# A change to a kernel

A Trainium2 kernel in raw Bass. Each change is traced through the code before it is run; then its result is given, and at the end why.

## The kernel

This version passes the check below. Parts that the changes do not touch are left out, as marked.

~~~python
import concourse.bass as bass
from concourse import mybir
from contextlib import ExitStack
F32 = mybir.dt.float32
F32R = mybir.dt.float32r
U8 = mybir.dt.uint8
I32 = mybir.dt.int32
ALU = mybir.AluOpType
ACT = mybir.ActivationFunctionType
AX = mybir.AxisListType
P = 128
B, N, D = 8, 2048, 128
T = N // P
W = B * D
# ... lines 15 to 17 left out
SKIP = 4
# ... lines 19 to 38 left out
def run_slots(eng, slot, n, head=2, tail=3):
    for t in range(head):
        slot(Tile(t))
    with eng.Fori(head // 2, (n - tail) // 2) as i:
        slot(Tile(0, i))
        slot(Tile(1, i))
    for t in range(n - tail, n):
        slot(Tile(t))
class Chain:
    def __init__(self, eng, sem, links):
        self.eng, self.sem, self.links = eng, sem, links
# ... lines 50 to 58 left out
class Program:
    def __init__(self, nc, ctx):
        self.nc, self.ctx, self.live = nc, ctx, []
    def sem(self, name):
        self.live.append(self.nc.alloc_semaphore(name))
        return self.live[-1]
# ... lines 65 to 67 left out
            def _(pool):
                for sem in self.live:
                    pool.sem_clear(sem)
        for sem in self.live:
            self.nc.release_semaphore(sem)
        self.live = []
    def sems(self, name, n=2):
        return [self.sem(f"{name}{k}") for k in range(n)]
    def sb(self, ctx, name, shape, dt=F32):
        return ctx.enter_context(self.nc.sbuf_tensor(name, shape, dt))
    def ps(self, ctx, name, shape):
        return ctx.enter_context(self.nc.psum_tensor(name, shape, F32))
class LayerNorm:
# ... lines 81 to 87 left out
        self.scale = prog.sb(ctx, f"{name}_scale", [P, blocks])
# ... lines 89 to 95 left out
    def vector(self, dve, t, x, later, part=None):
        lo, hi = part or (0, self.blocks)
# ... lines 98 to 123 left out
    def scalar(self, act, t, x, out, done, part=None):
        lo, hi = part or (0, self.blocks)
        if lo == 0:
            act.wait_ge(self.scaled, t + 1)
        for b in range(lo, hi):
            last = act.activation(out[:, b], x[:, b], ACT.Relu, bias=self.shift[:, b:b + 1],
                                  scale=self.scale[:, b:b + 1])
        if hi == self.blocks:
            last.then_inc(done, 1)
def prepare(prog, io, keep, x, adj, a_col, wc_t):
# ... lines 134 to 136 left out
    with ExitStack() as ctx:
        a_sb = prog.sb(ctx, "a_sb", [P, T, N])
        ident = keep["ident"]
# ... lines 140 to 143 left out
        x_in, h_out = prog.sems("px_in"), prog.sems("ph_out")
        ln_done = prog.sem("pln_done")
        with ExitStack() as c1:
# ... lines 147 to 149 left out
            spread = prog.sb(c1, "spread", [P, 2, P])
# ... lines 151 to 154 left out
            def _(pe):
                pe.wait_ge(wa_spread, 2)
                for k in range(2):
                    pe.matmul(pw[:, k], spread[:, k], wct[:, :], start=True, stop=True).then_inc(wa_summed, 1)
            @block.sync
            def _(sp):
                sp.dma_start(acol[:, :], a_col).then_inc(wa_in, 16)
                sp.dma_start(wct[:, :], wc_t).then_inc(wa_in, 16)
                for t in range(2):
                    sp.dma_start(xt[:, t], x_tiles[t]).then_inc(x_in[t], 16)
                for t in range(T):
                    sp.dma_start(a_sb[:, t], adj_tiles[t]).then_inc(a_loaded, 16)
            @block.gpsimd
            def _(pool):
                pool.memset(ident[:, :], 0.0).then_inc(id_set, 1)
                pool.memset(keep["ones"][:, :], 1.0).then_inc(id_set, 1)
                pool.wait_ge(id_set, 2)
                pool.affine_select(out=ident[:, :], in_=ident[:, :], compare_op=ALU.not_equal, fill=1.0,
                                   base=0, pattern=[[-1, P]], channel_multiplier=1).then_inc(id_set, 1)
            @block.vector
            def _(dve):
                dve.wait_ge(id_set, 2)
                dve.wait_ge(wa_in, 32)
                for k in range(2):
                    dve.tensor_scalar(spread[:, k], keep["ones"][:, 0:1].to_broadcast([P, P]), acol[:, k:k + 1],
                                      None, ALU.mult).then_inc(wa_spread, 1)
                dve.wait_ge(wa_summed, 2)
                dve.tensor_copy(keep["wa"][:, :, :], pw[:, :, :])
        with ExitStack() as c2:
            stage = prog.sb(c2, "stage", [P, 2, T, P])
            at = prog.sb(c2, "at", [P, 2, T, P])
# ... lines 186 to 190 left out
            pt = prog.ps(c2, "p_pt", [P, 2, HALF, P])
            pst = prog.ps(c2, "p_sum", [P, 512])
            staged = prog.sem("staged")
            turned = prog.sem("turned")
            copied = prog.sem("copied")
            added = prog.sem("added")
            normed = prog.sem("normed")
# ... lines 198 to 204 stand in the diff
            rs_turned, rs_copied, rs_out = prog.sem("rs_turned"), prog.sem("rs_copied"), prog.sem("rs_out")
            block = c2.enter_context(nc.Block())
            @block.sync
            def _(sp):
                def slot(t):
                    if t.within(0, T):
# ... lines 211 to 218 stand in the diff
                        sp.dma_start(io["mT"][t.n], mt[:, t.par]).then_inc(mask_out[t.par], 16)
                    if t.within(1, T + 1):
                        u = t - 1
                        sp.wait_ge(ln_done, u.n + 1)
                        sp.dma_start(io["h0"][u.n], ht[:, u.par]).then_inc(h_out[u.par], 16)
# ... lines 224 to 230 stand in the diff
            def _(act):
                def slot(t):
                    if t.within(0, T):
                        if t.within(2, T):
                            act.wait_ge(turned, t.n * 2 - 2)
                        act.wait_ge(a_loaded, 16 * T)
                        act.activation(stage[:, t.par].rearrange("p c j -> p (c j)"), a_sb[:, t.n],
                                       ACT.Copy, accum_out=sums[:, 1, bass.ds(t.n, 1)]).then_inc(staged, 1)
# ... lines 239 to 245 stand in the diff
                            for c in range(HALF):
                                k = h * HALF + c
                                last = act.activation(at[:, u.par, k], pt[:, h, c], ACT.Copy,
                                                      accum_out=part[:, u.par, k:k + 1])
                            last.then_inc(copied, 1)
                    if t.within(2, T + 2):
                        u = t - 2
                        if u.within(2, T):
                            act.wait_ge(h_out[u.par], u.pair * 16)
                        ln.scalar(act, u.n, xt[:, u.par], ht[:, u.par], ln_done)
                run_slots(act, slot, T + 2, 2, 4)
                act.wait_ge(rs_turned, 1)
                act.activation(keep["rsT"][0:T, :], pst[0:T, 0:P], ACT.Copy).then_inc(rs_copied, 1)
            @block.vector
            def _(dve):
                sym, row, dia, col = (sums[:, j] for j in range(4))
# ... lines 262 to 268 left out
                dve.tensor_reduce(dia, an[:, 0], AX.X, ALU.add).then_inc(ready, 1)
                def slot(t):
                    if t.within(0, T):
                        dve.wait_ge(copied, t.n * 2 + 2)
                        if t.within(2, T):
                            dve.wait_ge(an_out[t.par], t.pair * 16)
                        dve.tensor_tensor(an[:, t.par], at[:, t.par], a_sb[:, :, bass.ts(t.n, P)],
                                          ALU.add).then_inc(added, 1)
# ... lines 277 to 279 left out
                        if t.within(2, T):
                            dve.wait_ge(mask_out[t.par], t.pair * 16)
                        dve.tensor_scalar(mt[:, t.par], at[:, t.par], 0.0, None, ALU.not_equal).then_inc(masked, 1)
# ... lines 283 to 285 left out
                        dve.tensor_reduce(small[:, 0], an[:, t.par], AX.X, ALU.add).then_inc(totalled, 1)
                        dve.tensor_tensor(col, col, part[:, t.par], ALU.add).then_inc(totalled, 1)
                        dve.wait_ge(totalled, t.n * 3 + 2)
                        dve.tensor_tensor(sym, sym, small[:, 0], ALU.add).then_inc(totalled, 1)
# ... lines 290 to 295 left out
                dve.tensor_copy(keep["rs"][:, :], row)
# ... lines 297 to 299 left out
                dve.tensor_scalar(safe, positive, -1.0, 1.0, ALU.mult, ALU.add).then_inc(ready, 1)
                dve.tensor_tensor(small[:, 3], sym, positive, ALU.mult).then_inc(ready, 1)
                dve.wait_ge(ready, 6)
                dve.tensor_tensor(safe, safe, small[:, 3], ALU.add).then_inc(ready, 1)
                dve.scalar_tensor_tensor(deg, row, 1.0, col, ALU.add, ALU.add).then_inc(ready, 1)
                dve.wait_ge(ready, 8)
                dve.tensor_tensor(keep["deg3"][:, :], deg, dia, ALU.subtract).then_inc(ready, 1)
# ... lines 307 to 311 left out
            def _(pool):
                pool.memset(keep["halves"][:, :], -0.5).then_inc(powered, 1)
                pool.wait_ge(powered, 1)
                ln.pool_setup(pool)
                run_slots(pool, lambda t: ln.pool(pool, t.n, ln_done, t.within(1, T)), T, 2, 2)
                pool.wait_ge(ready, 9)
                pool.tensor_tensor(small[:, 3], small[:, 1], keep["halves"][:, :], ALU.pow).then_inc(powered, 1)
# ... lines 319 to 332 left out
def product(prog, io, keep, name, adj_d, h_in, weights, kind, x_in_d=None):
    nc = prog.nc
    scale = {"L0": keep["dinv"], "L3": keep["dinv3"]}.get(kind)
    uses_h = kind in ("L0", "L3")
    uses_x = kind == "L0"
    with ExitStack() as ctx:
        n_ = lambda s: f"{name}_{s}"
        g_hi = prog.sb(ctx, n_("g_hi"), [P, T, W], F32R)
        g_lo = prog.sb(ctx, n_("g_lo"), [P, T, W], F32R)
        a_raw = prog.sb(ctx, n_("a_raw"), [P, T, P])
        a_hi = prog.sb(ctx, n_("a_hi"), [P, 2, T, P], F32R)
        a_lo = prog.sb(ctx, n_("a_lo"), [P, 2, T, P], F32R)
        v = prog.sb(ctx, n_("v"), [P, B, D])
        ut = prog.sb(ctx, n_("ut"), [P, B, P])
# ... lines 347 to 349 left out
        wsb = prog.sb(ctx, n_("w"), [P, weights["w"].shape[1]])
        acc = prog.ps(ctx, n_("acc"), [P, 2, W])
# ... lines 352 to 356 left out
        ident = keep["ident"]
# ... lines 358 to 360 left out
        w_in = prog.sem(n_("w_in"))
        g_in = prog.sems(n_("g_in"), 4)
        g_high = prog.sem(n_("g_high"))
        g_low = prog.sem(n_("g_low"))
        a_in = prog.sem(n_("a_in"))
        a_high = prog.sem(n_("a_high"))
        a_low = prog.sem(n_("a_low"))
        h_in_s = prog.sems(n_("h_in"))
# ... lines 369 to 373 left out
        projected = prog.sem(n_("projected"))
        po_read = prog.sem(n_("po_read"))
# ... lines 376 to 378 left out
        h_out = prog.sem(n_("h_out"))
# ... lines 380 to 388 left out
            extra["brow"] = prog.sb(ctx, n_("brow"), [P, D])
            n_w = 2
        if kind == "L2b":
            extra["bcol"] = prog.sb(ctx, n_("bcol"), [P, 1])
            extra["rsrow"] = prog.sb(ctx, n_("rsrow"), [P, N])
            n_w = 3
        small = prog.sb(ctx, n_("small"), [P, 2, B])
        block = ctx.enter_context(nc.Block())
# ... lines 397 to 480 left out
            def _(pool):
                ln.pool_setup(pool)
                pool.tensor_tensor(keep["dinv3"][:, :], keep["deg3"][:, :], keep["halves"][:, :], ALU.pow)
                run_slots(pool, lambda t: ln.pool(pool, t.n, h_done, t.within(1, T)), T, 2, 2)
        @block.vector
        def _(dve):
# ... lines 487 to 518 left out
                    dve.tensor_scalar(v[:, :, :], v[:, :, :], keep["dinv3"][:, bass.ds(u.n, 1)], None,
                                      ALU.mult).then_inc(evacuated, 1)
                else:
                    dve.tensor_copy(v[:, :, :], a2).then_inc(evacuated, 1)
            def tail(u, part):
                if kind == "L0" and part == 1:
                    links.step(u.n)
                    dve.wait_ge(h_done, u.n + 1)
                    for j, col in ((0, keep["s1"]), (1, keep["s2"])):
                        wa = extra["wa"][:, j].unsqueeze(1).to_broadcast([P, B, D])
# ... lines 529 to 543 left out
                if kind in ("L2a", "L2b"):
# ... lines 545 to 547 left out
                    if kind == "L2a":
                        bias = extra["brow"][:, :].unsqueeze(1).to_broadcast([P, B, D])
                        s = keep["rs"][:, bass.ds(u.n, 1)]
                    else:
                        bias = extra["rsrow"][:, bass.ts(u.n, P)].unsqueeze(1).to_broadcast([P, B, P])
# ... lines 553 to 555 left out
                if kind == "L3":
                    for k in range(2):
# ... lines 558 to 564 left out
                        last.then_inc(po_read, 1)
# ... lines 566 to 576 left out
        def _(pe):
            pe.wait_ge(w_in, 16 * n_w)
            def main(t, s0, s1):
                if s0 == 0:
                    if t.within(2, T):
                        pe.wait_ge(evacuated, t.n - 1)
                    pe.wait_ge(a_low, t.n + 1)
                for s in range(s0, s1):
                    if t.i is None and t.off == 0:
                        pe.wait_ge(g_low, s + 1)
# ... lines 587 to 601 left out
            def project(u, k):
                pe.wait_ge(ut_ready, u.n + 1)
                if kind == "L3":
                    if k == 1 or u.within(1, T):
                        pe.wait_ge(po_read, u.n * 2 + k)
                elif u.within(1, T):
                    pe.wait_ge(x_done if kind == "L0" else h_done, u.n)
                if kind in ("L0", "L2a"):
                    for b in range(B):
                        last = pe.matmul(po[:, b], ut[:, b], wsb[:, :], start=True, stop=True)
                else:
                    for c in range(2):
                        last = pe.matmul(po[:, 4 * c:4 * c + 4], wsb[:, k * P:(k + 1) * P],
                                         ut[:, 4 * c:4 * c + 4], start=True, stop=True)
                last.then_inc(projected, 1)
            def slot(t):
                pieces = [(0, 5), (5, 11), (11, T)]
                for j, (s0, s1) in enumerate(pieces):
                    if t.within(0, T):
                        main(t, s0, s1)
                    if t.within(1, T + 1):
                        if j == 0:
                            turn(t - 1)
# ... lines 625 to 630 stand in the diff
        mT = prog.sb(ctx, "c_mT", [P, T, T, P], U8)
        wsb = prog.sb(ctx, "c_w", [P, D])
        bounds = prog.sb(ctx, "c_bounds", [P, 3, B])
        is_wide = prog.sb(ctx, "c_is_wide", [P, 1], I32)
        factors = prog.sb(ctx, "c_factors", [P, 3, B, T])
        w_in, mT_in = prog.sem("c_w_in"), prog.sem("c_mT_in")
        shared = dict(mT=mT, wsb=wsb, bounds=bounds, is_wide=is_wide, factors=factors, mT_in=mT_in, w_in=w_in)
        attention_ranges(prog, io, keep, weights, shared)
        attention_near(prog, io, keep, shared)
        attention_wide(prog, io, keep, shared)
def attention_ranges(prog, io, keep, weights, shared):
    nc = prog.nc
    bounds, factors = shared["bounds"], shared["factors"]
    with ExitStack() as ctx:
# ... lines 645 to 652 left out
        ps = prog.ps(ctx, "g_ps", [P, 3, 512])
# ... lines 654 to 657 left out
        ident = keep["ident"]
        block = ctx.enter_context(nc.Block())
        @block.sync
        def _(sp):
            sp.dma_start(shared["wsb"][:, :], weights).then_inc(shared["w_in"], 16)
            sp.wait_ge(s["s2_copied"], 1)
            sp.dma_start(io["s2row"], s2T[:, :]).then_inc(s["stored"], 16)
            sp.wait_ge(s["e_copied"], 1)
            sp.dma_start(io["erow"], erow[:, 1].rearrange("p b t -> p (b t)")).then_inc(s["stored"], 16)
            sp.wait_ge(s["stored"], 32)
        @block.gpsimd
        def _(pool):
            pool.memset(ones[:, :], 1.0).then_inc(s["ones_set"], 1)
        @block.scalar
        def _(act):
            for t in range(T):
                act.dma_start(shared["mT"][:, t], io["mT"][t]).then_inc(shared["mT_in"], 16)
            act.wait_ge(s["s2_turned"], 1)
            act.activation(s2T[:, :], ps[:, 0, 0:P], ACT.Copy).then_inc(s["s2_copied"], 1)
            act.wait_ge(s["drawn"], 3)
            act.activation(erow[:, 0], dist[:, 0], ACT.Exp).then_inc(s["e_ready"], 1)
            act.activation(factors[:, 0], dist[:, 1], ACT.Exp).then_inc(s["e_ready"], 1)
            act.activation(factors[:, 2], dist[:, 1], ACT.Exp, scale=ALPHA)
            act.wait_ge(s["e_turned"], 1)
            act.activation(erow[:, 1].rearrange("p b t -> p (b t)"), ps[:, 0, 0:P],
                           ACT.Copy).then_inc(s["e_copied"], 1)
        @block.tensor
        def _(pe):
            pe.transpose(ps[:, 0, 0:P], s2[:, :, :].rearrange("p b t -> p (b t)"),
                         ident[:, :]).then_inc(s["s2_turned"], 1)
            pe.wait_ge(s["ends_own"], 3)
            pe.transpose(ps[0:2 * B, 1, 0:P], ends[:, :, :].rearrange("p k b -> p (k b)"),
                         ident[:, :]).then_inc(s["ends_turned"], 1)
            pe.wait_ge(s["ones_set"], 1)
            pe.wait_ge(s["ends_own"], 5)
            pe.matmul(ps[:, 2, 0:2 * B], ones[:, :], apart[:, :], start=True, stop=True).then_inc(s["spread"], 1)
# ... lines 694 to 725 left out
def attention_near(prog, io, keep, shared):
    nc = prog.nc
    BANK = 3
    NBANK = -(-T // BANK)
    DEPTH = 4
    QUARTERS, QT = 4, T // 4
# ... lines 732 to 735 left out
    mT, factors, wsb = shared["mT"], shared["factors"], shared["wsb"]
    with ExitStack() as ctx:
        hb = prog.sb(ctx, "n_hb", [P, 2, T, D + 1])
        row = prog.sb(ctx, "n_row", [P, 2, N])
        cols = prog.sb(ctx, "n_cols", [P, 2, 3, T])
# ... lines 741 to 743 left out
        ut = prog.sb(ctx, "n_ut", [P, QT, P])
# ... lines 745 to 747 left out
        acc = prog.ps(ctx, "n_acc", [P, NBANK, 512])
        pq = prog.ps(ctx, "n_pq", [P, 2, 512])
        ln = LayerNorm(prog, ctx, "nln", T)
        ident = keep["ident"]
        sem, sems = (lambda s: prog.sem(f"n_{s}")), (lambda s: prog.sems(f"n_{s}"))
        ones_set, cols_set = sem("ones_set"), sem("cols_set")
        h_in, r_in = sems("h_in"), sems("r_in")
        raised, masked, used = sem("raised"), sem("masked"), sem("used")
        rec_own, normed = sem("rec_own"), sem("normed")
        u_turned, ut_ready, projected = sem("u_turned"), sem("ut_ready"), sem("projected")
        x_in, x_done, x_out = sem("x_in"), sem("x_done"), sem("x_out")
        h_done, h_out = sem("h_done"), sem("h_out")
        block = ctx.enter_context(nc.Block())
# ... lines 761 to 773 left out
                def store(b):
                    sp.wait_ge(x_done, b.n * QUARTERS + QUARTERS)
                    sp.dma_start(batch_view(io["x2"])[b.n], xt[:, :, :]).then_inc(x_out, 16)
                    sp.wait_ge(h_done, b.n + 1)
                    sp.dma_start(batch_view(io["h2"])[b.n], hn[:, :, :]).then_inc(h_out, 16)
# ... lines 779 to 793 left out
        def _(pool):
            with pool.If(wide_flag(pool, shared) == 0):
                ln.pool_setup(pool)
                pool.memset(hb[:, :, :, D:D + 1], 1.0).then_inc(ones_set, 1)
                run_slots(pool, lambda b: ln.pool(pool, b.n, h_done, b.within(1, B)), B, 2, 2)
# ... lines 799 to 903 left out
                def project(b, q):
                    pe.wait_ge(ut_ready, b.n * QUARTERS + q + 1)
                    if q or b.within(1, B):
                        pe.wait_ge(x_done, b.n * QUARTERS + q)
                    for c in range(QT):
                        last = pe.matmul(pq[:, 1, c * D:(c + 1) * D], ut[:, c], wsb[:, :], start=True, stop=True)
                    last.then_inc(projected, 1)
# ... lines 911 to 919 left out
def attention_wide(prog, io, keep, shared):
    nc = prog.nc
    BANK = 3
    NBANK = -(-T // BANK)
    QUARTERS, QT = 4, T // 4
# ... lines 925 to 927 left out
    mT, wsb, bounds = shared["mT"], shared["wsb"], shared["bounds"]
# ... lines 929 to 937 left out
        ut = prog.sb(ctx, "c_ut", [P, QT, P])
        xt = prog.sb(ctx, "c_xt", [P, T, D])
        hn = prog.sb(ctx, "c_hn", [P, T, D])
        cols = prog.sb(ctx, "c_cols", [P, 2, 2, T])
        mtmp = prog.sb(ctx, "c_mtmp", [P, 3, T])
        low = prog.sb(ctx, "c_low", [P, 2])
# ... lines 944 to 946 left out
        acc = prog.ps(ctx, "c_acc", [P, NBANK, 512])
        pq = prog.ps(ctx, "c_pq", [P, 2, 512])
        ln = LayerNorm(prog, ctx, "cln", T)
        ident = keep["ident"]
        sem, sems = (lambda s: prog.sem(f"c_{s}")), (lambda s: prog.sems(f"c_{s}"))
        ones_set, mrow_set, adj_in = sem("ones_set"), sem("mrow_set"), sems("adj_in")
        h_in, row_in = sems("h_in"), sem("row_in")
        max_own, maxed = sem("max_own"), sem("maxed")
        r_turned, r_copied, r_out, r_in = sem("r_turned"), sem("r_copied"), sem("r_out"), sems("r_in")
        z_ready, exped, masked, used = sem("z_ready"), sem("exped"), sem("masked"), sem("used")
        rec_own, normed = sem("rec_own"), sem("normed")
        u_turned, ut_ready, projected = sem("u_turned"), sem("ut_ready"), sem("projected")
        x_in, x_done, x_out = sem("x_in"), sem("x_done"), sem("x_out")
        h_done, h_out = sem("h_done"), sem("h_out")
        block = ctx.enter_context(nc.Block())
# ... lines 962 to 983 left out
                def store(b):
                    sp.wait_ge(h_done, b.n + 1)
                    sp.dma_start(batch_view(io["h2"])[b.n], hn[:, :, :]).then_inc(h_out, 16)
                    sp.dma_start(batch_view(io["x2"])[b.n], xt[:, :, :]).then_inc(x_out, 16)
# ... lines 988 to 1005 left out
        def _(pool):
            with pool.If(wide_flag(pool, shared) == 1):
                ln.pool_setup(pool)
                pool.memset(hb[:, :, :, D:D + 1], 1.0).then_inc(ones_set, 1)
                run_slots(pool, lambda b: ln.pool(pool, b.n, h_done, b.within(1, B)), B, 2, 2)
# ... lines 1011 to 1158 left out
                def project(b, q):
                    pe.wait_ge(ut_ready, b.n * QUARTERS + q + 1)
                    if q:
                        pe.wait_ge(x_done, b.n * QUARTERS + q)
                    for c in range(QT):
                        last = pe.matmul(pq[:, 1, c * D:(c + 1) * D], ut[:, c], wsb[:, :], start=True, stop=True)
                    last.then_inc(projected, 1)
# ... lines 1166 to 1178 left out
THIRD_AT = (0, 171, 342)
# ... lines 1180 to 1195 left out
    block = lambda s: RESIDUE_AT[s] * 512
# ... lines 1197 to 1200 left out
    piece = lambda m: block(m % SKIP) + THIRD_AT[m // SKIP]
# ... lines 1202 to 1217 left out
def recurrences(prog, io, keep, weights):
# ... lines 1219 to 1223 left out
    before = [sum(len(g) for g in gates[:k]) for k in range(NU + 1)]
    NG = before[NU]
# ... lines 1226 to 1229 left out
        bias = prog.sb(ctx, "r_bias", [P, 3, SKIP, 4])
        pair = range(2)
        raw = [prog.sb(ctx, f"r_raw{k}", [P, N]) for k in pair]
# ... lines 1233 to 1246 left out
        ps = [prog.ps(ctx, f"r_ps{k}", [P, 4, 512]) for k in pair]
        ident = keep["ident"]
        ln = LayerNorm(prog, ctx, "rln", T)
        sem, sems = (lambda s: prog.sem(f"r_{s}")), (lambda s: prog.sems(f"r_{s}"))
        w_in, b_in, w_high, w_split = sem("w_in"), sem("b_in"), sem("w_high"), sem("w_split")
        b_ready = sem("b_ready")
        h_in, raw_high, raw_split = sems("h_in"), sems("raw_high"), sems("raw_split")
        summed, activated = sems("summed"), sems("activated")
        own, cell_ready, squashed = sems("own"), sems("cell_ready"), sems("squashed")
        state, high, low = sems("state"), sems("high"), sems("low")
        x_in, x_out = sems("x_in"), sems("x_out")
        turned, x_done, h_done, h_out, last_out = (sem(s) for s in (
            "turned", "x_done", "h_done", "h_out", "last_out"))
# ... lines 1260 to 1263 left out
            def _(sp):
                for k, name in enumerate(("wih", "whh")):
                    sp.dma_start(hx[k][:, :].rearrange("p (l g) -> p l g", g=G4), weights[name]).then_inc(w_in, 16)
                for k, name in enumerate(("bih", "bhh")):
                    sp.dma_start(bias[:, k], weights[name]).then_inc(b_in, 16)
                for k in pair:
                    sp.dma_start(raw[k][:, :], io["hT"][k]).then_inc(h_in[k], 16)
            @block.scalar
            def _(act):
                act.wait_ge(w_in, 32)
                for k in range(2):
                    act.activation(w_hi[:, k].rearrange("p l g -> p (l g)"), hx[k][:, :], ACT.Copy).then_inc(w_high, 1)
                for k in pair:
                    act.wait_ge(h_in[k], 16)
                    act.activation(raw_hi[k][:, :], raw[k][:, :], ACT.Copy).then_inc(raw_high[k], 1)
            @block.vector
            def _(dve):
                dve.wait_ge(b_in, 32)
                dve.tensor_tensor(bias[:, 2], bias[:, 0], bias[:, 1], ALU.add).then_inc(b_ready, 1)
                for k in range(2):
                    dve.wait_ge(w_high, k + 1)
                    dve.tensor_tensor(w_lo[:, k].rearrange("p l g -> p (l g)"), hx[k][:, :],
                                      w_hi[:, k].rearrange("p l g -> p (l g)").bitcast(F32),
                                      ALU.subtract).then_inc(w_split, 1)
                for k in pair:
                    dve.wait_ge(raw_high[k], 1)
                    dve.tensor_tensor(raw_lo[k][:, :], raw[k][:, :], raw_hi[k][:, :].bitcast(F32),
                                      ALU.subtract).then_inc(raw_split[k], 1)
        block = ctx.enter_context(nc.Block())
# ... lines 1293 to 1300 left out
        def pairs(eng, slot, peeled=2):
# ... lines 1302 to 1323 left out
            def store(i, load):
                for k in pair:
                    sp.wait_ge(x_done, i * 2 + k + 1)
                    sp.dma_start(batch_view(io["x3"])[i * 2 + k], xt[k][:, :, :]).then_inc(x_out[k], 16)
                for k in pair:
                    sp.wait_ge(h_done, i * 2 + k + 1)
                    out = h_out if result(i, k) is hn else last_out
                    sp.dma_start(batch_view(io["h3"])[i * 2 + k], result(i, k)).then_inc(out, 16)
                    if load:
                        sp.wait_ge(x_out[k], i * 16 + 16)
                        load_x(i + 1, k)
# ... lines 1335 to 1525 left out
def perceptron(prog, io, keep, weights, out):
    nc = prog.nc
    with ExitStack() as ctx:
        w2 = prog.sb(ctx, "m_w2", [P, 2, D])
        vec = prog.sb(ctx, "m_vec", [P, 9])
        z = prog.sb(ctx, "m_z", [P, 2, 2, W])
        hid = prog.sb(ctx, "m_hid", [P, 2, 2, W])
        o2 = prog.sb(ctx, "m_o2", [P, T, W])
# ... lines 1534 to 1536 left out
        aff = prog.sb(ctx, "m_aff", [P, 3, 4])
# ... lines 1538 to 1542 left out
        sem, sems = (lambda s: prog.sem(f"m_{s}")), (lambda s: prog.sems(f"m_{s}"))
        w_in, v_in, powered, aff_own = (sem(s) for s in ("w_in", "v_in", "powered", "aff_own"))
        z_in, x_in, x_out = sems("z_in"), sems("x_in"), sem("x_out")
# ... lines 1546 to 1548 left out
        ident = keep["ident"]
        block = ctx.enter_context(nc.Block())
        @block.sync
        def _(sp):
            sp.dma_start(vec[:, :], weights["vec"]).then_inc(v_in, 16)
            sp.dma_start(w2[:, :, :], weights["w2"]).then_inc(w_in, 16)
            def load(t):
                if t.within(2, T):
                    sp.wait_ge(h_ready, t.n * 2 - 2)
                sp.dma_start(z[:, t.par], io["z1"][t.n]).then_inc(z_in[t.par], 16)
# ... lines 1559 to 1563 left out
            def store(t):
                sp.wait_ge(x_done, t.n + 1)
                sp.dma_start(out_tiles[t.n], x_all[:, t.n]).then_inc(x_out, 16)
# ... lines 1567 to 1580 left out
        def _(pool):
            half = keep["halves"]
            for j in range(3):
                pool.wait_ge(aff_own, 6 * j + 2)
                pool.tensor_tensor(var[:, j:j + 1], var[:, j:j + 1], half[:, 0:1], ALU.pow).then_inc(powered, 1)
        @block.scalar
        def _(act):
            act.wait_ge(aff_own, 12)
            def hidden(t):
                for k in range(2):
                    if k == 0 and t.within(2, T):
                        act.wait_ge(o_summed, t.n * 2 - 2)
                    act.wait_ge(z_in[t.par], t.pair * 16 + 16)
                    act.activation(hid[:, t.par, k], z[:, t.par, k], ACT.Relu, bias=aff[:, k, 1:2],
                                   scale=aff[:, k, 0:1]).then_inc(h_ready, 1)
            run_slots(act, hidden, T, 2, 2)
            def final(t):
                if t.within(2, T):
                    act.wait_ge(turned, t.n - 1)
# ... lines 1600 to 1608 stand in the diff
            for k in range(2):
                affine(dve, k, keep["bn1"][:, k].rearrange("p c s -> p (c s)"), 3 * k)
            def collect(t):
                for c in range(2):
                    n = t.n * 2 + c
                    dve.wait_ge(o_summed, n + 1)
                    dve.tensor_scalar(o2[:, t.n, c * 512:(c + 1) * 512], po[:, c], 1.0, None, ALU.mult)
                    dve.bn_stats(bn2[:, n], po[:, c]).then_inc(o_read, 1)
            run_slots(dve, collect, T, 2, 2)
            dve.wait_ge(o_read, 2 * T)
            affine(dve, 2, bn2[:, :, :].rearrange("p c s -> p (c s)"), 6)
            def final(t):
                dve.wait_ge(turned, t.n + 1)
                dve.tensor_tensor(x_all[:, t.n], pt[:, t.par], x_all[:, t.n], ALU.add).then_inc(x_done, 1)
# ... lines 1623 to 1626 left out
        def _(pe):
            pe.wait_ge(w_in, 16)
            def multiply(t):
                for c in range(2):
                    for k in range(2):
# ... lines 1632 to 1634 left out
                        last = pe.matmul(po[:, c], w2[:, k], hid[:, t.par, k, c * 512:(c + 1) * 512],
                                         start=(k == 0), stop=(k == 1))
                    last.then_inc(o_summed, 1)
            run_slots(pe, multiply, T, 2, 2)
            def final(t):
                pe.wait_ge(y_ready, t.n + 1)
                if t.within(2, T):
                    pe.wait_ge(x_done, t.n - 1)
                for b in range(B):
# ... lines 1644 to 1657 stand in the diff
        io["rsrow"] = nc.dram_tensor("rsrow", [T, P], F32).ap()
        io["s2row"] = nc.dram_tensor("s2row", [B * T, P], F32).ap()
        io["erow"] = nc.dram_tensor("erow", [B * T, P], F32).ap()
        io["rrow"] = nc.dram_tensor("rrow", [2 * T, P], F32).ap()
        keep = {k: prog.sb(ctx, f"k_{k}", s) for k, s in dict(
            ident=[P, P], ones=[P, 2], halves=[P, T], rs=[P, T], rsT=[P, P], dinv=[P, T], ndinv=[P, T],
            deg3=[P, T], dinv3=[P, T], wa=[P, 2, D], s1=[P, B, T], s2=[P, B, T], bn1=[P, 2, 2 * T, 6]).items()}
        prepare(prog, io, keep, x, adj, wa, wcT)
        product(prog, io, keep, "l0", io["anorm"], io["h0"], dict(w=w0), "L0",
# ... lines 1667 to 1676 stand in the diff
    import concourse.bacc as _bacc
    from concourse.bass_utils import run_bass_kernel_spmd as _run
    a = {k: _np.asarray(v) for k, v in inputs.items()}
    column = _np.array([column_of(n) for n in range(N)])
    node = _np.argsort(column)
# ... lines 1682 to 1687 stand in the diff
        "wc": a["L1_gnn_W"],
        "wg0": a["L2_gnn_Wg0"],
        "bg0": a["L2_gnn_bg0"],
        "wg1": a["L2_gnn_Wg1"],
        "bg1": a["L2_gnn_bg1"].reshape(D, 1),
        "wih": a["L2_gnn_Wih"].transpose(2, 0, 1),
        "whh": a["L2_gnn_Whh"].transpose(2, 0, 1),
        "bih": a["L2_gnn_bih"].reshape(SKIP, 4, D).transpose(2, 0, 1),
        "bhh": a["L2_gnn_bhh"].reshape(SKIP, 4, D).transpose(2, 0, 1),
        "w1": a["L3_gnn_W1"].T,
        "w2": a["L3_gnn_W2"].T.reshape(2, P, D).transpose(1, 0, 2),
        "vec": _np.stack([a[f"L3_gnn_{n}1"].reshape(2, P)[k] for k in range(2) for n in ("b", "g", "be")]
# ... lines 1700 to 1706 left out
    network(nc, out=out, **args)
    r = _run(nc, [{f"in_{k}_dram": v for k, v in lay.items()}], core_ids=[0])
    return r.results[0]["out_0_dram"][:, column]
~~~

## The check

Each version is built for the chip and then run in the instruction-level simulator with its race detector on. The run must end, and the outputs must be finite and agree with the reference within bounds. A version can fail by a data race, a semaphore race, a deadlock, NaN or inf, wrong values, a read of memory that it has not written, or a refusal by the build. The simulator fills memory that was never written with NaN and refuses most reads of bytes that still belong to an earlier tile.

## Change 1, to the kernel above

~~~diff
--- before.py
+++ after.py
@@ -198,7 +198,6 @@
             masked = prog.sem("masked")
             totalled = prog.sem("totalled")
             an_out = prog.sems("an_out")
-            at_out = prog.sems("at_out")
             mask_out = prog.sems("mask_out")
             powered = prog.sem("powered")
             ready = prog.sem("deg_ready")
@@ -211,8 +210,6 @@
                         if t.within(2, T):
                             sp.wait_ge(ln_done, t.n - 1)
                             sp.dma_start(xt[:, t.par], x_tiles[t.n]).then_inc(x_in[t.par], 16)
-                        sp.wait_ge(copied, t.n * 2 + 2)
-                        sp.dma_start(io["adjT"][t.n], at[:, t.par]).then_inc(at_out[t.par], 16)
                         sp.wait_ge(normed, t.n + 1)
                         sp.dma_start(io["anorm"][t.n], an[:, t.par]).then_inc(an_out[t.par], 16)
                         sp.wait_ge(masked, t.n + 1)
@@ -224,7 +221,7 @@
                 run_slots(sp, slot, T + 1)
                 sp.wait_ge(rs_copied, 1)
                 sp.dma_start(io["rsrow"], keep["rsT"][0:T, :]).then_inc(rs_out, 16)
-                for s in at_out + an_out + mask_out + h_out:
+                for s in an_out + mask_out + h_out:
                     sp.wait_ge(s, 16 * HALF)
                 sp.wait_ge(rs_out, 16)
             @block.scalar
@@ -239,7 +236,7 @@
                     if t.within(1, T + 1):
                         u = t - 1
                         if u.within(2, T):
-                            act.wait_ge(at_out[u.par], u.pair * 16)
+                            act.wait_ge(masked, u.n - 1)
                             act.wait_ge(totalled, u.n * 3 - 3)
                         for h in range(2):
                             act.wait_ge(turned, u.n * 2 + h + 1)
@@ -625,6 +622,281 @@
                         elif j - 1 < halves:
                             project(t - 1, j - 1)
             run_slots(pe, slot, *slots)
+CH = 4
+CW = N // CH
+RING = 4
+def spread(prog, io, keep, name, jobs):
+    nc = prog.nc
+    J = len(jobs)
+    PIECES = CH * T
+    TOTAL = J * PIECES
+    UNITS = {"L2a": 8, "L2b": 8, "L3": 16}
+    OUT = 6
+    deep = any(j["kind"] == "L3" for j in jobs)
+    w_loads = 16 * sum({"L3": 1}.get(j["kind"], 2) for j in jobs)
+    chunks = [(n, c) for n in range(J) for c in range(CH)]
+    units_at = [sum(UNITS[jobs[n]["kind"]] for n, _ in chunks[:k]) for k in range(len(chunks) + 1)]
+    kind_of = lambda ch: jobs[chunks[ch][0]]["kind"]
+    with ExitStack() as ctx:
+        n_ = lambda s: f"{name}_{s}"
+        g_hi = prog.sb(ctx, n_("g_hi"), [P, T, W], F32R)
+        g_lo = prog.sb(ctx, n_("g_lo"), [P, T, W], F32R)
+        raw = prog.sb(ctx, n_("raw"), [P, RING, CW])
+        a_hi = prog.sb(ctx, n_("a_hi"), [P, RING, CW], F32R)
+        a_lo = prog.sb(ctx, n_("a_lo"), [P, RING, CW], F32R)
+        hraw = prog.sb(ctx, n_("hraw"), [P, 2, W])
+        ut = prog.sb(ctx, n_("ut"), [P, B, CW])
+        res = prog.sb(ctx, n_("res"), [P, OUT, CW])
+        row = prog.sb(ctx, n_("row"), [P, N])
+        wsb = [prog.sb(ctx, n_(f"w{k}"), [P, j["w"].shape[1]]) for k, j in enumerate(jobs)]
+        brow = prog.sb(ctx, n_("brow"), [P, D]) if not deep else None
+        bcol = prog.sb(ctx, n_("bcol"), [P, 1]) if not deep else None
+        dT = prog.sb(ctx, n_("dT"), [T, P]) if deep else None
+        acc = prog.ps(ctx, n_("acc"), [P, B, CW])
+        ident = keep["ident"]
+        sem, sems = (lambda s: prog.sem(n_(s))), (lambda s, n: prog.sems(n_(s), n))
+        raw_in, h_in, w_in, row_in = sems("raw_in", RING), sems("h_in", 2), sem("w_in"), sem("row_in")
+        fixed, a_high, a_low, used = sem("fixed"), sem("a_high"), sem("a_low"), sem("used")
+        g_high, g_low = sem("g_high"), sem("g_low")
+        summed, copied, projected = sem("summed"), sems("copied", 2), sem("projected")
+        po_read, res_ready, res_out = sem("po_read"), sem("res_ready"), sems("res_out", OUT)
+        d_turned, d_copied, d_out = sem("d_turned"), sem("d_copied"), sem("d_out")
+        block = ctx.enter_context(nc.Block())
+        def wait_used(eng, gp):
+            if gp % T == T - 1:
+                eng.wait_ge(summed, (gp // T + 1) * B)
+            else:
+                eng.wait_ge(used, gp - gp // T + 1)
+        def diagonal(gp):
+            c, s = gp % PIECES // T, gp % T
+            return deep and s // CH == c
+        def fixes(gp):
+            return sum(diagonal(k) for k in range(gp + 1))
+        def h_after(gp):
+            if gp < T:
+                return [gp]
+            return [h for h in range(T, J * T) if gp == ((h // T) * PIECES - T + h % T + RING if h % T < 12 else
+                                                         (h // T) * PIECES + RING + 2 + h % T - 12)]
+        def ended_at(gp):
+            return gp // T - 1 if gp % T == RING - 2 and gp >= T else None
+        @block.sync
+        def _(sp):
+            def piece(gp):
+                if gp >= RING:
+                    sp.wait_ge(a_low, gp - RING + 1)
+                sp.dma_start(raw[:, gp % RING], io["pieces"][gp % PIECES // T, gp % T]).then_inc(raw_in[gp % RING], 16)
+            def features(h):
+                if h >= 2:
+                    sp.wait_ge(g_low, h - 1)
+                if h >= T:
+                    for g in range(2):
+                        u = units_at[h // T * CH - CH + h % T // CH] + g * CH + h % CH
+                        sp.wait_ge(res_out[u % OUT], 16 * (u // OUT + 1))
+                sp.dma_start(hraw[:, h % 2], jobs[h // T]["h"][h % T].rearrange("p b f -> p (b f)"))\
+                  .then_inc(h_in[h % 2], 16)
+            def weights():
+                for k, j in enumerate(jobs):
+                    sp.dma_start(wsb[k][:, :], j["w"]).then_inc(w_in, 16)
+                    if j["kind"] == "L2a":
+                        sp.dma_start(brow[:, :], j["b"].partition_broadcast(P)).then_inc(w_in, 16)
+                    if j["kind"] == "L2b":
+                        sp.dma_start(bcol[:, :], j["b"]).then_inc(w_in, 16)
+                if deep:
+                    sp.wait_ge(d_copied, 1)
+                    sp.dma_start(io["d3row"], dT[:, :]).then_inc(d_out, 16)
+                    sp.wait_ge(d_out, 16)
+                sp.dma_start(row[:, :], io["d3row" if deep else "rsrow"].rearrange("t j -> (t j)")
+                             .partition_broadcast(P)).then_inc(row_in, 16)
+            def store(ch):
+                n, c = chunks[ch]
+                kind = jobs[n]["kind"]
+                for r in range(UNITS[kind]):
+                    u = units_at[ch] + r
+                    if kind == "L2a":
+                        to = io["h2b"][c * CH + r % CH][:, r // CH * 4:r // CH * 4 + 4, :].rearrange("p b f -> p (b f)")
+                    elif kind == "L2b":
+                        to = io["hT"][r][:, c * CW:(c + 1) * CW]
+                    else:
+                        to = io["z1"][c * CH + r % 8 // 2][:, r // 8, r % 2 * CW:(r % 2 + 1) * CW]
+                    if kind == "L2a":
+                        sp.wait_ge(po_read, u + 1)
+                    else:
+                        sp.wait_ge(res_ready, u + 1 - units_at[n * CH])
+                    sp.dma_start(to, res[:, u % OUT]).then_inc(res_out[u % OUT], 16)
+            for gp in range(TOTAL):
+                piece(gp)
+                if gp >= T and gp % T == RING + 2:
+                    store(gp // T - 1)
+                for h in h_after(gp):
+                    features(h)
+                if gp == 3:
+                    weights()
+            store(len(chunks) - 1)
+            last = units_at[-1]
+            for k in range(OUT):
+                sp.wait_ge(res_out[k], 16 * len(range(k, last, OUT)))
+        @block.scalar
+        def _(act):
+            def high(gp):
+                act.wait_ge(raw_in[gp % RING], 16 * (gp // RING + 1))
+                if diagonal(gp):
+                    act.wait_ge(fixed, fixes(gp))
+                if gp >= RING:
+                    wait_used(act, gp - RING)
+                act.activation(a_hi[:, gp % RING], raw[:, gp % RING], ACT.Copy).then_inc(a_high, 1)
+            def features(h):
+                act.wait_ge(h_in[h % 2], 16 * (h // 2 + 1))
+                if h >= T:
+                    wait_used(act, h // T * PIECES - T + h % T)
+                kind = jobs[h // T]["kind"]
+                sc = keep["dinv3"][:, h % T:h % T + 1] if kind == "L3" else 1.0
+                act.activation(g_hi[:, h % T], hraw[:, h % 2], ACT.Relu if kind == "L2b" else ACT.Copy,
+                               scale=sc).then_inc(g_high, 1)
+            def finish(ch):
+                kind = kind_of(ch)
+                if kind == "L3":
+                    for r in range(16):
+                        u = units_at[ch] + r
+                        act.wait_ge(projected, u + 1)
+                        if u >= OUT:
+                            act.wait_ge(res_out[u % OUT], 16 * (u // OUT))
+                        act.activation(res[:, u % OUT], acc[:, r % 8], ACT.Copy).then_inc(res_ready, 1)
+                    return
+                for b in range(0, B, 2):
+                    act.wait_ge(summed, ch * B + b + 1)
+                    act.activation(ut[:, b], acc[:, b], ACT.Copy).then_inc(copied[0], 1)
+            if deep:
+                act.wait_ge(d_turned, 1)
+                act.activation(dT[:, :], acc[0:T, 0, 0:P], ACT.Copy).then_inc(d_copied, 1)
+            for gp in range(TOTAL):
+                high(gp)
+                for h in h_after(gp):
+                    features(h)
+                if ended_at(gp) is not None:
+                    finish(ended_at(gp))
+            finish(len(chunks) - 1)
+        @block.vector
+        def _(dve):
+            def fix(gp):
+                if gp < TOTAL and diagonal(gp):
+                    at = gp % CH * P
+                    dve.wait_ge(raw_in[gp % RING], 16 * (gp // RING + 1))
+                    dve.tensor_tensor(raw[:, gp % RING, at:at + P], raw[:, gp % RING, at:at + P], ident[:, :],
+                                      ALU.add).then_inc(fixed, 1)
+            def low(gp):
+                dve.wait_ge(a_high, gp + 1)
+                if gp >= RING:
+                    wait_used(dve, gp - RING)
+                dve.tensor_tensor(a_lo[:, gp % RING], raw[:, gp % RING], a_hi[:, gp % RING].bitcast(F32),
+                                  ALU.subtract).then_inc(a_low, 1)
+            def features(h):
+                kind = jobs[h // T]["kind"]
+                dve.wait_ge(g_high, h + 1)
+                hi = g_hi[:, h % T].bitcast(F32)
+                if kind == "L2a":
+                    dve.tensor_tensor(g_lo[:, h % T], hraw[:, h % 2], hi, ALU.subtract).then_inc(g_low, 1)
+                elif kind == "L2b":
+                    dve.scalar_tensor_tensor(g_lo[:, h % T], hraw[:, h % 2], 0.0, hi, ALU.max,
+                                             ALU.subtract).then_inc(g_low, 1)
+                else:
+                    dve.scalar_tensor_tensor(g_lo[:, h % T], hraw[:, h % 2], keep["dinv3"][:, h % T:h % T + 1], hi,
+                                             ALU.mult, ALU.subtract).then_inc(g_low, 1)
+            def finish(ch):
+                n, c = chunks[ch]
+                kind = jobs[n]["kind"]
+                if ch == 0:
+                    dve.wait_ge(row_in, 16)
+                    dve.wait_ge(w_in, w_loads)
+                cols = row[:, c * CW:(c + 1) * CW]
+                for b in range(B) if kind == "L3" else range(1, B, 2):
+                    dve.wait_ge(summed, ch * B + b + 1)
+                    if kind == "L3":
+                        dve.tensor_tensor(ut[:, b], acc[:, b], cols, ALU.mult).then_inc(copied[0], 1)
+                    else:
+                        dve.tensor_copy(ut[:, b], acc[:, b]).then_inc(copied[1], 1)
+                for r in range(UNITS[kind]):
+                    u = units_at[ch] + r
+                    dve.wait_ge(projected, u + 1)
+                    if kind == "L3":
+                        dve.bn_stats(keep["bn1"][:, r // 8, c * 8 + r % 8, :], acc[:, r % 8]).then_inc(po_read, 1)
+                        continue
+                    if u >= OUT:
+                        dve.wait_ge(res_out[u % OUT], 16 * (u // OUT))
+                    if kind == "L2a":
+                        t = c * CH + r % CH
+                        dve.scalar_tensor_tensor(
+                            res[:, u % OUT].rearrange("p (b f) -> p b f", f=D),
+                            brow[:, :].unsqueeze(1).to_broadcast([P, 4, D]), keep["rs"][:, t:t + 1],
+                            acc[:, r].rearrange("p (b f) -> p b f", f=D), ALU.mult, ALU.add).then_inc(po_read, 1)
+                    else:
+                        dve.scalar_tensor_tensor(res[:, u % OUT], cols, bcol[:, 0:1], acc[:, r],
+                                                 ALU.mult, ALU.add).then_inc(po_read, 1)
+                        dve.wait_ge(po_read, u + 1)
+                        dve.tensor_scalar(res[:, u % OUT], res[:, u % OUT], 0.0, None, ALU.max).then_inc(res_ready, 1)
+                        continue
+            fix(0)
+            fix(1)
+            for gp in range(TOTAL):
+                fix(gp + 2)
+                low(gp)
+                for h in h_after(gp):
+                    features(h)
+                if ended_at(gp) is not None:
+                    finish(ended_at(gp))
+            finish(len(chunks) - 1)
+        @block.tensor
+        def _(pe):
+            def chunk(ch):
+                n, c = chunks[ch]
+                for s in range(T):
+                    gp = ch * T + s
+                    if c == 0:
+                        pe.wait_ge(g_low, n * T + s + 1)
+                    pe.wait_ge(a_low, gp + 1)
+                    for b in range(B):
+                        if s == 0 and ch:
+                            pe.wait_ge(po_read, units_at[ch] - B + b + 1)
+                            if kind_of(ch - 1) == "L3":
+                                pe.wait_ge(res_ready, units_at[ch] - B + b + 1)
+                        if s == 0 and ch == 0 and b == 0 and deep:
+                            pe.wait_ge(d_copied, 1)
+                        for lhs, rhs in ((g_hi, a_hi), (g_hi, a_lo), (g_lo, a_hi)):
+                            last = pe.matmul(acc[:, b], lhs[:, s, b * D:(b + 1) * D], rhs[:, gp % RING],
+                                             start=(s == 0 and lhs is g_hi and rhs is a_hi),
+                                             stop=(s == T - 1 and lhs is g_lo))
+                        if s == T - 1:
+                            last.then_inc(summed, 1)
+                    if s < T - 1:
+                        last.then_inc(used, 1)
+            def project(ch):
+                n, c = chunks[ch]
+                kind = jobs[n]["kind"]
+                for r in range(UNITS[kind]):
+                    if kind == "L2a":
+                        g, j = r // CH, r % CH
+                        pe.wait_ge(copied[0], ch * 4 + g * 2 + 2)
+                        pe.wait_ge(copied[1], ch * 4 + g * 2 + 2)
+                        for b in range(4):
+                            last = pe.matmul(acc[:, r, b * D:(b + 1) * D], ut[:, g * 4 + b, j * P:(j + 1) * P],
+                                             wsb[n][:, :], start=True, stop=True)
+                    elif kind == "L2b":
+                        pe.wait_ge(copied[r % 2], ch * 4 + r // 2 + 1)
+                        last = pe.matmul(acc[:, r], wsb[n][:, :], ut[:, r], start=True, stop=True)
+                    else:
+                        k, b = r // 8, r % 8
+                        pe.wait_ge(copied[0], ch * 8 + b + 1)
+                        if k:
+                            pe.wait_ge(po_read, units_at[ch] + b + 1)
+                            pe.wait_ge(res_ready, units_at[ch] + b + 1)
+                        last = pe.matmul(acc[:, b], wsb[n][:, k * P:(k + 1) * P], ut[:, b], start=True, stop=True)
+                    last.then_inc(projected, 1)
+            if deep:
+                pe.transpose(acc[0:T, 0, 0:P], keep["dinv3"][:, :], ident[:, :]).then_inc(d_turned, 1)
+            for ch in range(len(chunks)):
+                chunk(ch)
+                if ch == 0:
+                    pe.wait_ge(w_in, w_loads)
+                project(ch)
 def attention(prog, io, keep, weights):
     nc = prog.nc
     with ExitStack() as ctx:
@@ -1600,9 +1872,12 @@
                     act.activation(carrier[:, t.par:t.par + 1], keep["ones"][:, 0:1], ACT.Copy)
                 if t.i is None and t.off == 0:
                     act.wait_ge(aff_own, 18)
-                act.activation(y[:, t.par], o2[:, t.n], ACT.Identity, bias=aff[:, 2, 1:2],
+                c, j = t.n // CH, t.n % CH
+                o = o2[:, c * CH:c * CH + CH, :].rearrange("p q (b n) -> p (q b) n", n=CW)[:, :, j * P:(j + 1) * P]
+                act.activation(y[:, t.par].rearrange("p (b n) -> p b n", n=P), o, ACT.Identity, bias=aff[:, 2, 1:2],
                                scale=aff[:, 2, 0:1]).then_inc(y_ready, 1)
-            run_slots(act, final, T, 2, 2)
+            for t in range(T):
+                final(Tile(t))
         @block.vector
         def _(dve):
             dve.wait_ge(v_in, 16)
@@ -1644,14 +1919,15 @@
                     last = pe.transpose(pt[:, t.par, b], y[:, t.par, b * P:(b + 1) * P], ident[:, :])
                 last.then_inc(turned, 1)
             run_slots(pe, final, T, 2, 2)
-def network(nc, x, adj, w0, wa, wcT, wc, wg0, bg0, wg1, bg1, wih, whh, bih, bhh, w1, w2, vec, out):
+def network(nc, x, adj, adjT, w0, wa, wcT, wc, wg0, bg0, wg1, bg1, wih, whh, bih, bhh, w1, w2, vec, out):
     with ExitStack() as ctx:
         prog = Program(nc, ctx)
         io = {"adj": adj}
         for name in ("h0", "x1", "h1", "x2", "h2", "h2b", "x3", "h3"):
             io[name] = nc.dram_tensor(name, [T, P, B, D], F32).ap()
-        for name in ("adjT", "anorm"):
-            io[name] = nc.dram_tensor(name, [T, P, T, P], F32).ap()
+        io["anorm"] = nc.dram_tensor("anorm", [T, P, T, P], F32).ap()
+        io["pieces"] = adjT
+        io["d3row"] = nc.dram_tensor("d3row", [T, P], F32).ap()
         io["mT"] = nc.dram_tensor("mT", [T, P, T, P], U8).ap()
         io["hT"] = nc.dram_tensor("hT", [B, P, N], F32).ap()
         io["z1"] = nc.dram_tensor("z1", [T, P, 2, W], F32).ap()
@@ -1667,10 +1943,10 @@
                 x.rearrange("b (t p) f -> t p b f", p=P))
         attention(prog, io, keep, wc)
         prog.retire()
-        product(prog, io, keep, "l2a", io["adjT"], io["h2"], dict(w=wg0, b=bg0), "L2a")
-        product(prog, io, keep, "l2b", io["adjT"], io["h2b"], dict(w=wg1, b=bg1), "L2b")
+        spread(prog, io, keep, "l2", [dict(kind="L2a", h=io["h2"], w=wg0, b=bg0),
+                                      dict(kind="L2b", h=io["h2b"], w=wg1, b=bg1)])
         recurrences(prog, io, keep, dict(wih=wih, whh=whh, bih=bih, bhh=bhh))
-        product(prog, io, keep, "l3", io["adjT"], io["h3"], dict(w=w1), "L3")
+        spread(prog, io, keep, "l3", [dict(kind="L3", h=io["h3"], w=w1)])
         perceptron(prog, io, keep, dict(w2=w2, vec=vec), out)
 def kernel(**inputs):
     import numpy as _np
@@ -1682,6 +1958,7 @@
     lay = {
         "x": a["x"][:, node],
         "adj": a["adj"][node][:, node],
+        "adjT": a["adj"][node][:, node].T.reshape(T, P, CH, CW).transpose(2, 0, 1, 3),
         "w0": a["L0_gnn_W"],
         "wcT": a["L1_gnn_W"].T,
         "wa": a["L1_gnn_a"].reshape(2, D).T,
~~~

### Trace

1. Hunks in order.
- prepare: `at_out` and the `adjT` store go. The ACT wait before rewriting `at[:, u.par]` becomes `masked >= u.n - 1`.
- New `spread`: SBUF g_hi, g_lo, raw, a_hi, a_lo, hraw, ut, res, row, wsb, brow, bcol, dT. PSUM `acc` [P, 8, 512] fills all 8 banks. New semaphores.
- perceptron `final` on ACT: new view of `o2`, loop unrolled.
- network: new input adjT, `io["pieces"]`, `io["d3row"]`. L2a and L2b run in one `spread`, L3 in another; the three `product` calls go.
- kernel: host layout of adjT.

2. prepare. Does the new wait cover the readers of `at`? For u=2, `masked >= 1` covers the mask of tile 0, and `added` comes before it on DVE. The kept `totalled >= 3` is the last DVE increment of `totalled` in tile 0 and closes it.

3. SBUF for l2, bytes per partition: g_hi and g_lo 131072, raw/a_hi/a_lo 24576, hraw 8192, ut 16384, res 12288, row 8192, wsb 1024, brow 512, bcol 4. The total is 202244. `keep` adds about 5 KB: ident 512, rsT 512, wa 1024, s1/s2 1024, bn1 1536, six rows of 64, ones 8. About 207.3 KB against about 208 KiB fits.

4. Removed blocks. `product` holds a GpSimd block:
`pool.tensor_tensor(keep["dinv3"][:, :], keep["deg3"][:, :], keep["halves"][:, :], ALU.pow)`.
It sits with `ln.pool_setup`, under a condition that is left out. A LayerNorm after a product yields h1, which belongs to L0, and L0 stays. Old L2a led to h2b through a bias, L2b to hT, and L3 to bn1. The condition cannot be confirmed, but the ln calls point to L0 writing dinv3 before `spread` reads it. `rsrow` and `rs` are written in prepare.

5. h2b across jobs. Old L2a may have applied a relu before the store. New L2a stores it raw, and L2b applies Relu in g_hi and `max(0) - hi` in g_lo, which is consistent. `features(h)` for h=16 needs h2b tile 0: u = units_at[0] + g*4 + 0 = 0 and 4, and `store` writes tile c*4 + r%4 for r=0 and 4. For h=31, u = units_at[3] + g*4 + 3 = 27 and 31, issued by store(3) at gp=70. h_after puts h=28..31 at gp=70..73, after `store` in the same trip. The order holds.

6. res_out counts. u=0 waits `res_out[0] >= 16`. A later DMA on that slot (u=6) needs po_read 7, whose DVE write waited `res_out[0] >= 16`. There is one DMA in flight per slot.

7. Deadlock in chunk 0. PE s=0 needs g_low 1 and a_low 1. On SP, piece(4) waits a_low 1 and features(2) waits g_low 1; both can be met. ACT high(4) waits used >= 1, set after s=0.
finish(0) runs at gp=18 on ACT and DVE, after high/low(16..18). high(18) waits for gp 14: used >= 15, which exists. high(19) waits summed >= 8. PE s=15 needs g_low 16, issued at gp=15.
DVE finish(0), u=6, waits `res_out[0] >= 16`, so store(0) must issue. SP runs store(0) at gp=22, after piece(22), which waits a_low >= 19, that is low(18), issued before finish. store r=0 waits po_read 1 and goes ahead. No cycle.

8. wait_used numbers. For gp=16 it asks used >= 16 - 1 + 1 = 16. Chunk 0 gives 15 increments and s=0 of chunk 1 gives the 16th, which matches.
ACT features(16) at gp=52 waits for gp 48: g_hi[:, 0] is last read at chunk 3, s=0. DVE g_lo follows g_high.
h=28 at gp=70 waits for gp 60, long past. But PE chunk 4, s=12 needs g_low 29, and high(70) needs used of gp 66 (s=2), which needs only g_low 19. ACT features(28) needs store(3), which needs po_read from finish(3) at gp=66, earlier on DVE. Closed.
h=27 at gp=63 needs units of chunk 2, stored at gp=54.

9. PSUM in L2a project. r=0 (g=0) writes `acc[:, 0]` after copied[0] >= 2 and copied[1] >= 2, so banks 0..3 have been copied (ACT 0 and 2, DVE 1 and 3). r=4..7 wait for count 4, which covers banks 4..7. Four `start=True` matmuls write disjoint columns with no accumulation, and the Trainium skill's page "PSUM — Partial Sum Buffer" says first_mm clears bits, not data. The next chunk waits `po_read >= units_at[ch] - 8 + b + 1` for bank b.
`ut` is rewritten after `summed` of the next chunk, which follows project on PE, and matmuls complete in program order.

10. L2b. po_read counts one per unit across both jobs, so `po_read >= u + 1` orders the same-engine read. res_ready counts from 1 at u=32, and the store waits u + 1 - 32. Slot reuse is guarded by `res_out`.

11. L3 project. After `projected >= u + 1`, two engines read the same bank:
- ACT: `act.activation(res[:, u % OUT], acc[:, r % 8], ACT.Copy)`
- DVE: `dve.bn_stats(keep["bn1"]..., acc[:, r % 8])`

Does anything order one after the other? ACT waits on `projected` and `res_out`. DVE waits only on `projected` and then continues. Neither waits on `po_read` or `res_ready`. At chunk 0, r=0, both are released by the same increment and read bank 0 on all quadrants. The same page states that a ScalarE read against a VectorE read in one bank and quadrant raises PSUM_COLLISION with wrong data. This is an unordered bank conflict, repeated for all 64 units.
In L2 the two engines take different banks for the `ut` copies. There ACT reads bank b while PE finishes b+1, which is legal.

12. L3 deadlock check. ACT finish(0) at gp=18, u=6, needs store(0), reached once a_low >= 19. DVE low(18) comes before its finish. fix(20) at gp=18 is a diagonal piece (c=1, s=4) and waits raw_in[0] >= 96. piece(20) needs a_low >= 17, which is met. No hang. In `fix`, `at = gp % 4 * 128` matches s%4. The transpose into bank 0 is copied out before the first matmul (`d_copied`).

13. perceptron layout. z1 tile c*4+q now holds batches 2q and 2q+1 over 512 nodes. The `o2` view (q b) n gives 8 batches and the node slice j*128, which matches. bn1 indices c*8+b run 0..31.

14. Weighing. The build fits, the counts close, and no cycle appears. The writer of dinv3 rests on an unseen condition, but it likely survives, so that risk ranks second. The fault visible in the printed lines is in L3 of `spread`: ACT and DVE read the same PSUM bank on the same `projected` increment with nothing between them. The forecast is a PSUM bank conflict reported as a data race. A pass stays possible if the detector ignores two reads.

Verdict before the run: it fails with a data race (chance of passing: 36 in 100).

### Result

The version failed with a data race.

~~~text
PsumBankConflict: PSUM bank conflict (core 0): Activation READ(l3_acc) and the earlier DVE READ(l3_acc) both use PSUM bank 0, partitions 0-31, and nothing orders them: the earlier instruction is DVE instruction #2787 and engine Activation is only synchronized with DVE instructions through #2779.
Prior Instruction I-22033 : DVE BNStats wait:S[l3_projected]>=1 out=[dt.float32@k_bn1_set:[[384, 128], [1, 6]]] in=[dt.float32@l3_acc_set:[[4096, 128], [1, 512]]]  update:S[l3_po_read]++1
Current Instruction I-21585 : ACT Activation wait:S[l3_projected]>=1 out=[dt.float32@l3_res_set:[[3072, 128], [1, 512]]] in=[dt.float32@l3_acc_set:[[4096, 128], [1, 512]], 0, 1, 0] func=ActivationFunctionType.Copy  update:S[l3_res_ready]++1
~~~

## Trying a fix

Step 11 of the trace found this fault. DVE #2787 is `bn_stats` and I-21585 is the ACT copy, both reading bank 0 of `l3_acc` on `l3_projected >= 1`; ACT is synchronized with DVE only through #2779. The copy must wait for its unit's `po_read`.

~~~diff
--- before.py
+++ after.py
@@ -759,4 +759,5 @@
                         u = units_at[ch] + r
                         act.wait_ge(projected, u + 1)
+                        act.wait_ge(po_read, u + 1)
                         if u >= OUT:
                             act.wait_ge(res_out[u % OUT], 16 * (u // OUT))
~~~

Each `bn_stats` raises `po_read` once, so count u + 1 puts the DVE read of unit u before the ACT copy. PE already waits for both readers before it rewrites a bank, and `bn_stats` needs neither the copy nor `res_out` of its own unit, so no cycle appears. The run stopped inside L3, so wrong values there or in the perceptron's new view could still be hidden. A pass is likely. Chance of passing: 85 in 100.

The patched version passed the check.

The run confirms that the added wait orders the two reads and that no fault which the check finds was hidden behind them; the patched version was not run on a chip. This cures the fault and gives up the overlap of the two reads of one unit. "The copy must wait for its unit's `po_read`" is too strong: another mend is a `res_ready >= u + 1` wait before `bn_stats`, which fixes the opposite order.

## Why change 1 failed

The deciding rule is in the Trainium skill's page "PSUM — Partial Sum Buffer": two different engines must not access one bank and quadrant at once, reads included. On a chip the harm comes when the reads overlap, with status 1004 and mostly wrong data for colliding readers (not run). Nothing protected these lines before, since `spread` is new with the change; its PE waits hold back the next write, and they do not order the readers.

The trace in hindsight. Step 11 decided it, and its 64 units are 4 chunks of 16.

Step 3 says "About 207.3 KB"; 202244 + 5000 is 207244 bytes, or 207.2 KB, and the fit stands.

Step 4 rested on the left-out condition around the `dinv3` write, step 5 on a guess about the old relu, step 2 on left-out DVE lines for "last DVE increment", and step 3 on unprinted weight shapes. The message settles step 14's doubt: the detector counts two reads. The patched version keeps the same `dinv3` and relu code, so those doubts were no faults in the simulator.

To carry over. When a change lets two of TensorE, ScalarE and VectorE access one PSUM bank and quadrant, at the same bytes or at others, follow their waits: if no chain of waits puts one access after the completion of the other, the two are unordered and can collide, even when both are reads. Two consumers on different engines, in one bank and quadrant and released by the same producer increment, are such a pair unless a chain of waits also puts one after the completion of the other.
